# A change to a kernel

A Trainium2 kernel in raw Bass. Each change is traced through the code before it is run; then its result is given, and at the end why.

## The inputs

From the reference program:

~~~python
kernel_name = 'mk_perceiver_d2_seqx_r2_bd2e25'
~~~

The reference program's inputs, by name, type and shape:

~~~text
x: float32 [8, 64, 512]
ctx_768: float32 [8, 1601, 384]
mask_BxS_bf1: bool [8, 64]
mask_BxS2_bf1: bool [8, 1601]
L0_xattn_Wq: float32 [512, 512]
L0_xattn_Wk: float32 [384, 512]
L0_xattn_Wv: float32 [384, 512]
L0_xattn_Wout: float32 [512, 512]
L0_xattn_bout: float32 [512]
L0_attn_Wq: float32 [512, 512]
L0_attn_Wk: float32 [512, 512]
L0_attn_Wv: float32 [512, 512]
L0_ffn_router_weight: float32 [8, 512]
L0_ffn_router_bias: float32 [8]
L0_ffn_gate_up_proj: float32 [8, 512, 1024]
L0_ffn_gate_up_bias: float32 [8, 1024]
L0_ffn_down_proj: float32 [8, 512, 512]
L0_ffn_down_bias: float32 [8, 512]
L1_xattn_Wq: float32 [512, 128]
L1_xattn_Wk: float32 [384, 128]
L1_xattn_Wv: float32 [384, 512]
L1_xattn_W_film_in: float32 [512, 1024]
L1_xattn_b_film_in: float32 [1024]
L1_xattn_W_film_out: float32 [512, 1024]
L1_xattn_b_film_out: float32 [1024]
L1_xattn_g_norm_in: float32 [512]
L1_xattn_b_norm_in: float32 [512]
L1_xattn_g_norm_out: float32 [512]
L1_xattn_b_norm_out: float32 [512]
L1_xattn_g_ffn: float32 [512]
L1_xattn_b_ffn: float32 [512]
L1_xattn_W1: float32 [512, 2048]
L1_xattn_b1: float32 [2048]
L1_xattn_W2: float32 [2048, 512]
L1_xattn_b2: float32 [512]
L1_xattn_log_dt: float32 [512]
L1_xattn_A_re: float32 [512, 64]
L1_xattn_A_im: float32 [512, 64]
L1_xattn_C_re: float32 [512, 64]
L1_xattn_C_im: float32 [512, 64]
L1_xattn_D_skip: float32 [512]
L1_xattn_mod_gate: float32 []
L1_attn_Q: float32 [64, 512, 16]
L1_attn_K: float32 [64, 512, 16]
L1_attn_V: float32 [64, 512, 16]
L1_attn_W: float32 [512, 64, 16]
L1_ffn_W1: float32 [8, 512, 2048]
L1_ffn_b1: float32 [8, 2048]
L1_ffn_W2: float32 [8, 2048, 512]
L1_ffn_b2: float32 [8, 512]
L1_ffn_gate_W: float32 [512, 8]
L1_ffn_shared_W: float32 [512, 512]
L1_ffn_shared_b: float32 [512]
L1_ffn_gamma: float32 [512]
L1_ffn_beta: float32 [512]
~~~

## The kernel

This version passes the check below. Parts that the changes do not touch are left out, as marked.

~~~python
import math
from contextlib import ExitStack
from itertools import accumulate
import numpy as np
import concourse.bass as bass
from concourse import mybir
F32 = mybir.dt.float32
F32R = mybir.dt.float32r
U8 = mybir.dt.uint8
ALU = mybir.AluOpType
ACT = mybir.ActivationFunctionType
AXIS = mybir.AxisListType
P = 128
B, S, D = 8, 64, 512
TOK = B * S
TT = TOK // P
KC = D // P
# ... lines 18 to 25 left out
IDLE = 14
# ... lines 27 to 48 left out
        for semaphore in semaphores:
# ... lines 50 to 95 left out
class BlockNorm(Norm):
# ... lines 97 to 112 left out
    def shifts(self, pool, t):
        pool.wait_ge(self.rstd_ready, 2 * t + 3)
        self.core.nc.gpsimd.tensor_scalar(self.shift[:, t:t + 1], self.mv[:, t, 0:1], self.rstd[:, t:t + 1], -1.0,
                                          ALU.mult, ALU.mult).then_inc(self.shift_ready, 1)
    def act_rows(self, act, t):
        act.wait_ge(self.shift_ready, t + 1)
        self.core.nc.scalar.activation(self.normed[:, t, :], self.src[:, t, :], ACT.Identity, bias=self.shift[:, t:t + 1],
                                       scale=self.rstd[:, t:t + 1]).then_inc(self.normed_ready, 1)
    def scaled(self, dve, t):
        dve.wait_ge(self.mv_ready, t + 1)
        dve.wait_ge(self.rstd_ready, 2 * t + 3)
        self.core.nc.vector.tensor_scalar(self.normed[:, t, :], self.src[:, t, :], self.mv[:, t, 0:1], self.rstd[:, t:t + 1],
                                          ALU.subtract, ALU.mult).then_inc(self.normed_ready, 1)
def norm_stage(core, name, src, normed, normed_t, ident, gamma=None, beta=None, out=None, ahead=None):
    nc = core.nc
    with ExitStack() as ctx:
# ... lines 129 to 131 left out
        with nc.Block() as block:
# ... lines 133 to 147 left out
            if normed_t is not None:
                @block.tensor
                def _(pe):
                    for n in range(IDLE):
                        nc.tensor.transpose(tps[:, TT - 1, n % KC, :], ident[:, :], ident[:, :])
                    for t in range(TT):
                        pe.wait_ge(norm.normed_ready, norm.rows_ready(t))
                        for c in range(KC):
                            last = nc.tensor.transpose(tps[:, t, c, :], normed[:, t, c * P:(c + 1) * P], ident[:, :])
# ... lines 157 to 162 left out
def cross_attention_L0(core, normalise, hold, x, xn, xt, k, ident, w):
    nc = core.nc
    H, DH = 8, 64
    with ExitStack() as ctx:
# ... lines 167 to 243 left out
        with ExitStack() as c2:
# ... lines 245 to 273 left out
            with nc.Block() as block:
# ... lines 275 to 288 left out
                def _(pool):
                    nc.gpsimd.tensor_scalar(cxt[:, :, :, CTX:EVEN], ident[:, 0:2 * CC].rearrange("p (a c n) -> p a c n", a=2, n=1), 0.0, None,
                                            ALU.mult).then_inc(pad_ready, 1)
                    nc.gpsimd.tensor_scalar(cx[:, 0, :, CD:CD + 1], ident[:, 0:KT].rearrange("p (t n) -> p t n", n=1), 0.0, 1.0,
                                            ALU.mult, ALU.add).then_inc(pad_ready, 1)
                    nc.gpsimd.tensor_scalar(cx[:, 1, :, CD:CD + 1], ident[:, 0:KT].rearrange("p (t n) -> p t n", n=1), 0.0, None,
                                            ALU.mult).then_inc(pad_ready, 1)
                    nc.gpsimd.tensor_scalar(cx[:, :, :, CD + 1:WIDE], ident[:, 0:2 * KT].rearrange("p (a t n) -> p a t n", a=2, n=1), 0.0, None,
# ... lines 297 to 324 left out
                def _(pe):
# ... lines 326 to 340 left out
                    def turn(u, g):
# ... lines 342 to 346 left out
                        for t in range(a, b):
                            rows = P if t < KT - 1 else LAST
                            last = nc.tensor.transpose(t_ps[0:rows, g % 2, (t - a) * P:(t - a + 1) * P],
                                                       pr[:, t * P:t * P + rows], ident[:, :])
# ... lines 351 to 364 left out
                    def turn_out(u):
# ... lines 366 to 368 left out
                        for c in range(CC):
                            last = nc.tensor.transpose(ot_ps[:, c * P:(c + 1) * P], o[:, u % 2, c * P:(c + 1) * P],
                                                       ident[:, :])
# ... lines 372 to 511 left out
        with ExitStack() as c2:
# ... lines 513 to 521 left out
            with nc.Block() as block:
# ... lines 523 to 556 left out
                def _(dve):
# ... lines 558 to 561 left out
                    for t in range(TT):
# ... lines 563 to 568 left out
                        if 1 <= t < TT - 1:
                            norm.scaled(dve, t - 1)
                        if t == TT - 2:
                            norm.scaled(dve, t)
# ... lines 573 to 589 left out
def self_attention_L0(core, x, xn, ident, weights, norm, sent, back):
# ... lines 591 to 596 left out
    with ExitStack() as ctx:
# ... lines 598 to 607 left out
        ps = core.pb(ctx, "s0_ps", [P, 8, 512])
# ... lines 609 to 620 left out
        with nc.Block() as block:
# ... lines 622 to 633 left out
            def _(pe):
                for t in range(TT):
                    if t == TT - 1:
                        for n in range(IDLE):
                            nc.tensor.transpose(tps[:, t, n % KC, :], ident[:, :], ident[:, :])
                    pe.wait_ge(norm.normed_ready, t + 1)
                    for c in range(KC):
                        last = nc.tensor.transpose(tps[:, t, c, :], xn[:, t, c * P:(c + 1) * P], ident[:, :])
# ... lines 642 to 670 left out
                for t in range(TT):
                    pe.wait_ge(exp_ready, t + 1)
                    nc.tensor.transpose(ps[:, KC + t, P:2 * P], pr[:, t, :], ident[:, :]).then_inc(p_ready, 1)
# ... lines 674 to 678 left out
            def _(dve):
# ... lines 680 to 685 left out
                norm.scaled(dve, TT - 1)
# ... lines 687 to 760 left out
        self.before = core.sb(ctx, f"{name}_before", [P, P])
# ... lines 762 to 815 left out
def experts(core, name, x, xn, xt, acc, chosen, weights, shared, hidden, gated, normalise, sent, back, out, begun=None):
# ... lines 817 to 835 left out
    with ExitStack() as ctx:
# ... lines 837 to 867 left out
        ps = core.pb(ctx, f"{name}_ps", [P, 8, 512])
# ... lines 869 to 927 left out
        with nc.Block() as block:
# ... lines 929 to 957 left out
            def _(pe):
                def turn_norm(t):
                    pe.wait_ge(norm.normed_ready, t + 1)
                    for c in range(KC):
                        last = nc.tensor.transpose(tps[:, t, c, :], xn[:, t, c * P:(c + 1) * P], core.ident[:, :])
# ... lines 963 to 974 left out
                def idle(place, count):
                    for n in range(count):
                        nc.tensor.transpose(place[:, n % KC, :], core.ident[:, :], core.ident[:, :])
                if not begun:
                    idle(tps[:, TT - 1, :, :], IDLE)
# ... lines 980 to 992 left out
                else:
                    idle(x_ps, IDLE)
# ... lines 995 to 1020 left out
                def turn_rows():
                    for c in range(KC):
                        last = nc.tensor.transpose(x_ps[:, c, :], xr[:, c * P:(c + 1) * P], core.ident[:, :])
# ... lines 1024 to 1045 left out
                def gated_turn(e, t, fresh, q=1):
# ... lines 1047 to 1063 left out
                    for g in range(1, NG):
# ... lines 1065 to 1067 left out
                        if g == NG - 1:
                            if first:
                                idle(x_ps, IDLE)
# ... lines 1071 to 1101 left out
                def more_turn(e, t, n, q):
# ... lines 1103 to 1113 left out
                    for p in range(2):
                        pe.wait_ge(smooth, n * 2 + (p + 1))
                        for c in range(KC):
                            last = nc.tensor.transpose(ht_ps[:, p, c * P:(c + 1) * P], hr[:, p, c * P:(c + 1) * P], core.ident[:, :])
# ... lines 1118 to 1139 left out
            def _(dve):
# ... lines 1141 to 1150 left out
                if begun:
                    norm.feed(dve, TT - 1)
                    norm.scaled(dve, TT - 1)
# ... lines 1154 to 1486 left out
def self_attention_L1(core, x, ident, w, weights, norm):
# ... lines 1488 to 1498 left out
    with ExitStack() as ctx:
# ... lines 1500 to 1516 left out
        ps = core.pb(ctx, "s1_ps", [P, 8, 512])
# ... lines 1518 to 1528 left out
        with nc.Block() as block:
# ... lines 1530 to 1537 left out
            def _(pe):
# ... lines 1539 to 1567 left out
                def turn(u):
# ... lines 1569 to 1571 left out
                    for k in range(G):
                        last = nc.tensor.transpose(ps[:, t_bank[u % 2], k * P:(k + 1) * P], pr[:, u % AHEAD, k, :], ident[:, :])
# ... lines 1574 to 1677 left out
            def _(dve):
# ... lines 1679 to 1729 left out
                for u in range(U):
# ... lines 1731 to 1739 left out
                    if u >= NG + 2 and u % NG == 3:
                        norm.scaled(dve, u // NG - 1)
# ... lines 1742 to 1931 left out
def cross_attention_L1(core, normalise, hold, x, xn, xt, k, ident, w):
    with ExitStack() as aside:
        y = core.sb(aside, "x1_y", [P, TT, D], side="right")
        with ExitStack() as ctx:
# ... lines 1936 to 1938 left out
            top_attention(core, normalise, k, xn, xt, y, ct, spec_k, mix, ident, w)
# ... lines 1940 to 1945 left out
        after = AttentionWeights(core, hold, w, x, xn)
        feed_forward(core, x, xn, xt, y, ident, forward, after, norm)
    return after
def top_attention(core, normalise, k, xn, xt, c_t, ct, spec_k, mix, ident, w):
# ... lines 1950 to 1953 left out
    with ExitStack() as ctx:
# ... lines 1955 to 2017 left out
        with nc.Block() as block:
# ... lines 2019 to 2047 left out
            def _(pe):
# ... lines 2049 to 2120 left out
                def spectrum():
                    for c in range(KC):
                        last = nc.tensor.transpose(a_ps[0:S, c * P:(c + 1) * P], k[:, c, :], ident[:, :])
# ... lines 2124 to 2143 left out
                def body(b, after, later):
                    if b == 0:
                        pe.wait_ge(left_ready, HALVES)
                        for n in range(IDLE):
                            nc.tensor.transpose(a_ps[:, (n % KC) * P:(n % KC + 1) * P], ident[:, :], ident[:, :])
# ... lines 2149 to 2365 left out
        ps = core.pb(ctx, "mx_ps", [P, 8, 512])
# ... lines 2367 to 2468 left out
class Centred:
# ... lines 2470 to 2513 left out
    def act_rows(self, act, t):
        act.wait_ge(self.rstd_ready, t + 1)
        act.wait_ge(self.squares_ready, t + 1)
        self.core.nc.scalar.activation(self.normed[:, t, :], self.normed[:, t, :], ACT.Identity,
                                       scale=self.rstd[:, t:t + 1]).then_inc(self.normed_ready, 1)
# ... lines 2519 to 2535 left out
def mixing(core, forward, xs, y, spec_k, mix, scale, late, norm):
    nc = core.nc
    with ExitStack() as ctx:
        spec = core.sb(ctx, "mx_spec", [P, 2, 2, 2, D])
        ps = core.pb(ctx, "mx_ps2", [P, 8, 512])
        sp_ready, spec_ready, y_ready, scaled = core.sems(ctx, "mx", "sp_ready spec_ready y_ready scaled")
        with nc.Block() as block:
# ... lines 2543 to 2566 left out
            def _(dve):
                V = nc.vector
                def finish(t):
                    dve.wait_ge(y_ready, 4 * (t + 1))
                    V.tensor_tensor(y[:, t, :], ps[:, 4 + t, :], scale[:, t, :], ALU.mult).then_inc(scaled, 1)
                    dve.wait_ge(scaled, t + 1)
# ... lines 2573 to 2576 left out
                            dve.wait_ge(sp_ready, 4 * t + 2 * a + k + 1)
                            if t >= 2:
                                dve.wait_ge(y_ready, 4 * (t - 1))
                            V.tensor_tensor(spec[:, t % 2, k, a, :], ps[:, 2 * k + a, :], spec_k[:, a, :], ALU.mult).then_inc(spec_ready, 1)
                    if t >= 1:
                        finish(t - 1)
                finish(TT - 1)
            @block.scalar
            def _(act):
                norm.act_total(act, 0)
                norm.act_total(act, 1)
                norm.act_squares(act, 0)
                norm.act_squares(act, 1)
            @block.gpsimd
            def _(pool):
                norm.pool_half(pool)
                for t in range(2):
                    norm.pool_minus(pool, t)
                for t in range(2):
                    norm.pool_rstd(pool, t)
class ForwardWeights:
    def __init__(self, core, ctx, w, turned):
        self.w = w
        self.w1 = core.sb(ctx, "ff_w1", [P, KC, 2048], side="right")
        self.w2 = turned[:, :, :, :].rearrange("p a c n -> p (a c n)")[:, 0:2048 // P * D].rearrange("p (c n) -> p c n", n=D)
        self.b1 = core.sb(ctx, "ff_b1", [P, 2048 // P], side="right")
        bias = core.sb(ctx, "ff_b2", [P, D], side="right")
        spare = turned[:, :, :, :].rearrange("p a c n -> p (a c n)")[:, 2048 // P * D:2048 // P * D + 2 * D].rearrange("p (c n) -> p c n", n=D)
        self.rows = (bias[:, :], spare[:, 0, :], spare[:, 1, :])
        self.columns = core.sb(ctx, "ff_columns", [P, 2, KC], side="right")
        self.w1_in, self.w2_in, self.r_in = core.sems(ctx, "ffw", "w1_in w2_in r_in")
    def load_up(self, sp):
        w = self.w
        sp.dma_start(self.w1[:, :, :], w["L1_xattn_W1"].rearrange("(c p) n -> p c n", p=P)).then_inc(self.w1_in, 16)
        sp.dma_start(self.b1[:, :], w["L1_xattn_b1"]).then_inc(self.w1_in, 16)
        sp.dma_start(self.columns[:, 0, :], w["L1_xattn_g_ffn"]).then_inc(self.w1_in, 16)
        sp.dma_start(self.columns[:, 1, :], w["L1_xattn_b_ffn"]).then_inc(self.w1_in, 16)
    def load_down(self, sp):
        w = self.w
        sp.dma_start(self.w2[:, :, :], w["L1_xattn_W2"].rearrange("(c p) n -> p c n", p=P)).then_inc(self.w2_in, 16)
        for n, k in enumerate(("b2", "g_norm_out", "b_norm_out")):
            sp.dma_start(self.rows[n], bcast(w[f"L1_xattn_{k}"])).then_inc(self.r_in, 16)
def feed_forward(core, x, xn, xt, y, ident, forward, after, norm):
    nc = core.nc
    FC, R = 2048 // P, after.R
    LATE = R
    PARTS = ((0, 0), (1, 0), (0, 1))
    w1, w2, b1, rows, columns = forward.w1, forward.w2, forward.b1, forward.rows, forward.columns
    with ExitStack() as ctx:
        xs, w1s = after.xs, after.ws
        w2s = core.sb(ctx, "ff_w2s", [P, R, 2, D], F32R)
        h = core.sb(ctx, "ff_h", [P, 2, TOK])
        hs = core.sb(ctx, "ff_hs", [P, R, 2, TOK], F32R)
        ps = core.pb(ctx, "ff_ps", [P, 8, 512])
        out = BlockNorm(core, ctx, "n7", y, xn)
        t_ready, xv_ready, xh_ready, xl_ready, w1h_ready, w1l_ready, w2h_ready, w2l_ready, up_ready, g_ready, hh_ready, hl_ready, \
            down_ready, a_ready, b_ready, y_done, shifted, x_done, turn_ready, nh_ready, nl_ready = core.sems(
                ctx, "ff", "t_ready xv_ready xh_ready xl_ready w1h_ready w1l_ready w2h_ready w2l_ready up_ready g_ready hh_ready "
                "hl_ready down_ready a_ready b_ready y_done shifted x_done turn_ready nh_ready nl_ready")
        a_bank, u_bank = 0, 4
        tps = ps[:, 0:TT, :].rearrange("p t (c n) -> p t c n", c=KC)
        next_bank = 6
        following = after.norm
        def first(n):
            return w1[:, :, n * P:(n + 1) * P] if n < FC else after.tile(n - FC)
        def turned(t):
            return ps[:, next_bank + t % 2, :].rearrange("p (c n) -> p c n", c=KC)
        with nc.Block() as block:
            @block.sync
            def _(sp):
                after.load(sp)
            @block.gpsimd
            def _(pool):
                norm.pool_minus(pool, TT - 2)
                norm.pool_rstd(pool, TT - 2)
                norm.pool_rstd(pool, TT - 1)
                out.begin(pool)
                following.begin(pool)
                out.deviation(pool, 0)
                for t in range(TT):
# ... lines 2657 to 2663 stand in the diff
                    pe.wait_ge(w1l_ready, n + 1)
                    if n >= 2:
                        pe.wait_ge(g_ready, n - 1)
                    for c in range(KC):
                        for p, q in PARTS:
                            if n == 0:
                                pe.wait_ge((xh_ready, xl_ready)[q], c + 1)
                            last = nc.tensor.matmul(ps[:, u_bank + n % 2, :], w1s[:, n % R, p, c, :], xs[:, q, c, :],
                                                    start=(c == 0 and p + q == 0), stop=(c == KC - 1 and q == 1))
                    last.then_inc(up_ready, 1)
                def down(n, t):
                    for p, q in PARTS:
                        last = nc.tensor.matmul(ps[:, a_bank + t, :], hs[:, n % R, p, t * P:(t + 1) * P], w2s[:, n % R, q, :],
                                                start=(n == 0 and p + q == 0), stop=(n == FC - 1 and q == 1))
                    return last
                def turn_next(t):
                    pe.wait_ge(following.normed_ready, t + 1)
                    if t >= 2:
                        pe.wait_ge(nl_ready, t - 1)
                    for c in range(KC):
                        last = nc.tensor.transpose(turned(t)[:, c, :], xn[:, t, c * P:(c + 1) * P], ident[:, :])
                    last.then_inc(turn_ready, 1)
                for t in range(TT):
                    if t == TT - 1:
                        for n in range(IDLE):
                            nc.tensor.transpose(tps[:, t, n % KC, :], ident[:, :], ident[:, :])
                    norm.wait(pe, t)
                    for c in range(KC):
                        last = nc.tensor.transpose(tps[:, t, c, :], xn[:, t, c * P:(c + 1) * P], ident[:, :])
                    last.then_inc(t_ready, 1)
                up(0)
                for n in range(FC - LATE):
                    up(n + 1)
                    pe.wait_ge(w2l_ready, n + 1)
                    pe.wait_ge(hl_ready, n + 1)
                    for t in range(TT):
                        last = down(n, t)
                    last.then_inc(down_ready, 1)
                for n in range(FC - LATE + 1, FC):
                    up(n)
                for t in range(TT):
                    for n in range(FC - LATE, FC):
                        if t == 0:
                            pe.wait_ge(w2l_ready, n + 1)
                            pe.wait_ge(hl_ready, n + 1)
# ... lines 2709 to 2717 stand in the diff
                def first_high(n):
                    if n >= R:
                        act.wait_ge(up_ready, n - R + 1)
                    if n == FC:
                        act.wait_ge(after.in_q, 16)
                    nc.scalar.copy(w1s[:, n % R, 0, :, :], first(n)).then_inc(w1h_ready, 1)
                def second_high(n):
                    if n >= R:
                        act.wait_ge(down_ready, n - R + 1)
                    nc.scalar.copy(w2s[:, n % R, 0, :], w2[:, n, :]).then_inc(w2h_ready, 1)
                norm.act_rows(act, 0)
                norm.act_rows(act, 1)
                norm.act_total(act, TT - 2)
                act.wait_ge(forward.w1_in, 64)
                act.wait_ge(forward.w2_in, 16)
                first_high(0)
                norm.act_squares(act, TT - 2)
                first_high(1)
                norm.act_rows(act, TT - 2)
                second_high(0)
                second_high(1)
                first_high(2)
                for c in range(KC):
                    act.wait_ge(xv_ready, c + 1)
                    nc.scalar.copy(xs[:, 0, c, :], xt[:, c, :]).then_inc(xh_ready, 1)
                for n in range(FC):
                    act.wait_ge(up_ready, n + 1)
                    if n >= 2:
                        act.wait_ge(hl_ready, n - 1)
                    nc.scalar.activation(h[:, n % 2, :], ps[:, u_bank + n % 2, :], ACT.Gelu, bias=b1[:, n:n + 1]).then_inc(g_ready, 1)
                    act.wait_ge(g_ready, n + 1)
                    if n >= R:
                        act.wait_ge(down_ready, n - R + 1)
                    nc.scalar.copy(hs[:, n % R, 0, :], h[:, n % 2, :]).then_inc(hh_ready, 1)
                    first_high(n + 3)
                    if n + 2 < FC:
# ... lines 2754 to 2760 stand in the diff
            def _(dve):
                V = nc.vector
                def first_low(n):
                    dve.wait_ge(w1h_ready, n + 1)
                    V.tensor_tensor(w1s[:, n % R, 1, :, :], first(n), w1s[:, n % R, 0, :, :].bitcast(F32),
                                    ALU.subtract).then_inc(w1l_ready, 1)
                def second_low(n):
                    dve.wait_ge(w2h_ready, n + 1)
                    V.tensor_tensor(w2s[:, n % R, 1, :], w2[:, n, :], w2s[:, n % R, 0, :].bitcast(F32),
                                    ALU.subtract).then_inc(w2l_ready, 1)
                def x_value(c):
                    V.tensor_scalar(xt[:, c, :].rearrange("p (t n) -> p t n", t=TT), tps[:, :, c, :], columns[:, 0, c:c + 1],
                                    columns[:, 1, c:c + 1], ALU.mult, ALU.add).then_inc(xv_ready, 1)
                def x_low(c):
                    dve.wait_ge(xh_ready, c + 1)
                    V.tensor_tensor(xs[:, 1, c, :], xt[:, c, :], xs[:, 0, c, :].bitcast(F32), ALU.subtract).then_inc(xl_ready, 1)
                norm.last_statistics(dve)
                dve.wait_ge(forward.w1_in, 64)
                first_low(0)
                norm.last_row(dve)
                first_low(1)
                second_low(0)
                dve.wait_ge(t_ready, TT)
                x_value(0)
                for c in range(1, KC):
                    x_value(c)
                    x_low(c - 1)
                x_low(KC - 1)
                second_low(1)
                first_low(2)
                dve.wait_ge(forward.r_in, 48)
                for n in range(FC):
                    dve.wait_ge(hh_ready, n + 1)
                    V.tensor_tensor(hs[:, n % R, 1, :], h[:, n % 2, :], hs[:, n % R, 0, :].bitcast(F32), ALU.subtract).then_inc(hl_ready, 1)
                    first_low(n + 3)
                    if n + 2 < FC:
                        second_low(n + 2)
                    if n < TT:
                        V.tensor_tensor(y[:, n, :], y[:, n, :], rows[0], ALU.add).then_inc(b_ready, 1)
                    elif n < 2 * TT:
                        V.tensor_tensor(x[:, n - TT, :], x[:, n - TT, :], rows[2], ALU.add).then_inc(b_ready, 1)
                first_low(FC + R - 1)
                dve.wait_ge(b_ready, 2 * TT)
                def block_out(t):
                    dve.wait_ge(a_ready, t + 1)
                    V.tensor_tensor(y[:, t, :], y[:, t, :], ps[:, a_bank + t, :], ALU.add).then_inc(y_done, 1)
                    dve.wait_ge(y_done, t + 1)
                    out.feed(dve, t)
                    dve.wait_ge(out.mv_ready, t + 1)
                    V.scalar_tensor_tensor(xn[:, t, :], y[:, t, :], out.mv[:, t, 0:1], rows[1],
                                           ALU.subtract, ALU.mult).then_inc(shifted, 1)
                def block_next(t):
                    dve.wait_ge(shifted, t + 1)
                    dve.wait_ge(out.rstd_ready, 2 * t + 3)
                    V.scalar_tensor_tensor(x[:, t, :], xn[:, t, :], out.rstd[:, t:t + 1], x[:, t, :], ALU.mult, ALU.add).then_inc(x_done, 1)
                    dve.wait_ge(x_done, t + 1)
                    following.feed(dve, t)
                def next_low(t):
                    dve.wait_ge(nh_ready, t + 1)
# ... lines 2820 to 2831 stand in the diff
        x = core.sb(ctx, "x", [P, TT, D])
        xn = core.sb(ctx, "xn", [P, TT, D])
        xt = core.sb(ctx, "xt", [P, KC, TOK])
        k = core.sb(ctx, "k", [P, KC, S])
        ident = core.ident = core.sb(ctx, "ident", [P, P])
        x_in, = core.sems(ctx, "io", "x_in")
        sent = nc.dram_tensor("sent", (TILES * P, D), F32, kind="Internal").ap()
        back = nc.dram_tensor("back", (TILES * P + P, D), F32, kind="Internal").ap()
        with nc.Block() as block:
            @block.sync
            def _(sp):
                sp.dma_start(x[:, :, :], w["x"].rearrange("(t p) n -> p t n", p=P)).then_inc(x_in, 16)
                sp.dma_start(ident[:, :], w["ident"]).then_inc(x_in, 16)
                sp.wait_ge(x_in, 32)
        def norm(name):
            return lambda ahead=None: norm_stage(core, name, x, xn, xt, ident, ahead=ahead)
        with ExitStack() as hold:
            weights, norm_s0 = cross_attention_L0(core, norm("n0"), hold, x, xn, xt, k, ident, w)
            self_attention_L0(core, x, xn, ident, weights, norm_s0, sent, back)
        moe_L0(core, x, xn, xt, w, sent, back)
        core.clear()
        with ExitStack() as hold:
            weights = cross_attention_L1(core, norm("n3"), hold, x, xn, xt, k, ident, w)
            norm_e1 = BlockNorm(core, ctx, "e1_n", x, xn, side="right")
            self_attention_L1(core, x, ident, w, weights, norm_e1)
        core.clear()
        moe_L1(core, x, xn, xt, w, norm_e1, sent, back, out)
    core.clear()
def laid_out(inputs):
    a = {k: np.asarray(v) for k, v in inputs.items()}
    evens_first = np.concatenate([np.arange(0, D, 2), np.arange(1, D, 2)])
    token = np.arange(P)
    same = token[:, None] // S == token[None, :] // S
    ahead = token[None, :] - token[:, None]
    theta = (np.float32(10000.0) ** (np.float32(-2.0) * np.arange(D // 2, dtype=np.float32) / np.float32(D))).astype(np.float32)
    angle = theta[:, None] * (np.arange(TOK) % S).astype(np.float32)[None, :]
    per_head = lambda m: m.transpose(1, 2, 0).reshape(D, -1)
    w = {
        "x": a["x"].reshape(TOK, D),
        "ctx": a["ctx_768"],
        "ctxT": np.ascontiguousarray(a["ctx_768"].transpose(0, 2, 1)),
        "ident": np.eye(P, dtype=np.float32),
        "L0_xattn_Wq": a["L0_xattn_Wq"],
        "L0_xattn_WkT": np.ascontiguousarray(a["L0_xattn_Wk"].T),
        "L0_xattn_Wv": a["L0_xattn_Wv"],
        "L0_xattn_Wout": a["L0_xattn_Wout"],
        "L0_xattn_bout": a["L0_xattn_bout"],
        "L0_attn_Wq": a["L0_attn_Wq"][evens_first].T,
        "L0_attn_Wk": a["L0_attn_Wk"][evens_first].T,
        "L0_attn_Wv": a["L0_attn_Wv"].T,
        "rope_cos": np.cos(angle),
        "rope_sin": np.sin(angle),
        "mask_L0": np.where(same & (ahead <= 1), 0.0, NEG).astype(np.float32),
        "mask_L1": np.where(same & (ahead <= 0), 0.0, NEG).astype(np.float32),
        "L0_ffn_router_weight": a["L0_ffn_router_weight"].T,
        "L0_ffn_router_bias": a["L0_ffn_router_bias"],
        "L0_ffn_gate_up_proj": a["L0_ffn_gate_up_proj"],
        "L0_ffn_gate_up_bias": a["L0_ffn_gate_up_bias"].reshape(EXPERTS, -1, P).transpose(0, 2, 1),
        "L0_ffn_down_proj": a["L0_ffn_down_proj"],
        "L0_ffn_down_bias": a["L0_ffn_down_bias"],
        "L1_attn_Q": per_head(a["L1_attn_Q"]),
        "L1_attn_K": per_head(a["L1_attn_K"]),
        "L1_attn_V": per_head(a["L1_attn_V"]),
        "L1_attn_W": a["L1_attn_W"].transpose(2, 1, 0).reshape(-1, D),
        "L1_ffn_b1": a["L1_ffn_b1"].reshape(EXPERTS, -1, P).transpose(0, 2, 1),
        "L1_ffn_b1_rows": a["L1_ffn_b1"].reshape(EXPERTS, 2, 2, 512).transpose(0, 2, 1, 3),
        "mask_x": a["mask_BxS_bf1"].reshape(1, TOK).view(np.uint8),
        "mask_ctx": a["mask_BxS2_bf1"].view(np.uint8),
        "before": (token[:, None] < token[None, :]).astype(np.float32),
        "numbers": np.tile(np.arange(1, P + 1, dtype=np.float32), (P, 1)),
        "final_wide": np.stack([token + 1, token + 1 + P], axis=1).astype(np.float32),
        "final_narrow": np.stack([token + 1, np.where(token < S, token + 1 + P, -TOK)], axis=1).astype(np.float32),
        "two_eyes": np.tile(np.eye(S, dtype=np.float32), (2, 1)),
        "L1_xattn_WkT": a["L1_xattn_Wk"].T,
        "L1_xattn_mod_gate": a["L1_xattn_mod_gate"].reshape(1, 1),
        **{k: a[k] for k in ("L1_ffn_W1", "L1_ffn_W2", "L1_ffn_b2", "L1_ffn_gate_W", "L1_ffn_shared_W", "L1_ffn_shared_b",
                             "L1_ffn_gamma", "L1_ffn_beta")},
        **{f"L1_xattn_{k}": a[f"L1_xattn_{k}"] for k in (
            "Wq", "Wv", "W_film_in", "b_film_in", "W_film_out", "b_film_out", "g_norm_in", "b_norm_in", "g_norm_out",
            "b_norm_out", "W1", "W2", "b2", "A_re", "A_im", "C_re", "C_im", "D_skip")},
# ... lines 2912 to 2926 left out
~~~

## The check

Each version is built for the chip and then run in the instruction-level simulator with its race detector on. The run must end, and the outputs must be finite and agree with the reference within bounds. A version can fail by a data race, a semaphore race, a deadlock, NaN or inf, wrong values, a read of memory that it has not written, or a refusal by the build. The simulator fills memory that was never written with NaN and refuses most reads of bytes that still belong to an earlier tile.

## Change 1, to the kernel above

~~~diff
--- before.py
+++ after.py
@@ -2657,7 +2657,8 @@
                     if t + 1 < TT:
                         out.deviation(pool, t + 1)
                     following.deviation(pool, t)
-                    following.shifts(pool, t)
+                    if t + 1 < TT:
+                        following.shifts(pool, t)
             @block.tensor
             def _(pe):
                 def up(n):
@@ -2709,9 +2710,8 @@
                         last = down(n, t)
                     last.then_inc(a_ready, 1)
                 for t in range(TT):
-                    for n in range(IDLE):
-                        if t == TT - 1:
-                            nc.tensor.transpose(ps[:, u_bank, (n % KC) * P:(n % KC + 1) * P], ident[:, :], ident[:, :])
+                    for n in range(IDLE if t > 0 else 0):
+                        nc.tensor.transpose(ps[:, u_bank, (n % KC) * P:(n % KC + 1) * P], ident[:, :], ident[:, :])
                     turn_next(t)
             @block.scalar
             def _(act):
@@ -2754,7 +2754,8 @@
                         second_high(n + 2)
                 first_high(FC + R - 1)
                 for t in range(TT):
-                    following.act_rows(act, t)
+                    if t + 1 < TT:
+                        following.act_rows(act, t)
                     act.wait_ge(turn_ready, t + 1)
                     nc.scalar.copy(xs[:, 0, :, t * P:(t + 1) * P], turned(t)).then_inc(nh_ready, 1)
             @block.vector
@@ -2820,12 +2821,15 @@
                     here = xs[:, :, :, t * P:(t + 1) * P]
                     V.tensor_tensor(here[:, 1, :, :], turned(t), here[:, 0, :, :].bitcast(F32), ALU.subtract).then_inc(nl_ready, 1)
                 block_out(0)
-                block_next(0)
                 for t in range(1, TT):
                     block_out(t)
-                    block_next(t)
-                    next_low(t - 1)
-                next_low(TT - 1)
+                    block_next(t - 1)
+                block_next(TT - 1)
+                next_low(0)
+                next_low(1)
+                following.scaled(dve, TT - 1)
+                for t in range(2, TT):
+                    next_low(t)
 def build_program(nc, w, out):
     with ExitStack() as ctx:
         core = Core(nc, ctx)
~~~

### Trace

1. The hunks, in order.
 - Pool: `following.shifts(pool, t)` now runs for t = 0..2 only. It touches `shift`, `shift_ready`.
 - PE: 14 idle transposes into `ps[:, u_bank, ...]` (bank 4) now precede `turn_next(t)` for t = 1, 2, 3, where before only t = 3 had them.
 - ACT: `following.act_rows(act, t)` runs for t = 0..2. It touches `xn`, `normed_ready`. The wait on `turn_ready` and the copy still run for every t.
 - DVE: `block_next` lags `block_out` by one trip, `next_low` moves behind all of them, and `following.scaled(dve, TT - 1)` is new. It touches `xn[:, 3, :]`, `normed_ready`, `mv_ready`, `rstd_ready`, `nl_ready`. TT = 512 / 128 = 4.

2. Pool hunk. `shifts` waits on `rstd_ready` at 2t+3 and adds 1 to `shift_ready`, so that semaphore now ends at 3. The reader in this block is `act.wait_ge(self.shift_ready, t + 1)`, with values 1, 2, 3 for t = 0..2. No one here waits for 4. `scaled` takes `mv[:, t, 0:1]` and `rstd[:, t:t + 1]` and needs no `shift`. This closes.

3. PE hunk. Does the idle write into bank 4 meet a reader? Bank `u_bank + n % 2` is 4 for even n; the last Gelu that reads it is n = 14. Before the first idle transpose at t = 1, PE has passed `pe.wait_ge(hl_ready, n + 1)` for n = 15, that is 16. The low part for n = 15 waits for `hh_ready` 16, and ACT waits `g_ready` n+1 before each high copy, so Gelu 14 is complete. `turned` uses banks 6 and 7, and the sums being read by `block_out` are in banks 0..3. `range(IDLE if t > 0 else 0)` is 14 or 0, and columns stay within 512. This closes.

4. DVE order, written out: out0; out1, next0; out2, next1; out3, next2; next3; low0, low1; scaled3; low2, low3. Can the block part stall?
 - `block_out(t)` waits `a_ready` t+1, from PE's late downs, which depend on nothing after them.
 - `block_next(t)` waits `shifted` t+1, already issued by DVE, and `out.rstd_ready` 2t+3, from `out.deviation(pool, t)`.
 - Pool runs out.dev0, then out.dev1, following.dev0, shifts0, out.dev2, following.dev1, and so on. out.dev(t+1) needs block_out(t+1), which now precedes block_next(t), so Pool is fed in the order it asks. The body of `deviation` is left out; its name and place give the statistics of row t.
 No cycle appears.

5. The tail as a possible deadlock. turn0 needs `normed_ready` 1 (act_rows 0). ACT copies, giving `nh_ready` 1. act_rows 1, turn1, copy1 give `nh_ready` 2. low0 and low1 then run and give `nl_ready` 1 and 2. turn2 needs `nl_ready` 1 and `normed_ready` 3. turn3 needs `nl_ready` 2 and `normed_ready` 4. scaled3 follows low1 and waits for `mv_ready` 4 (next3's feed, already issued) and `rstd_ready` 9 (following.dev3). ACT's copy2 waits `turn_ready` 3, copy3 waits 4; low2 and low3 wait `nh_ready` 3 and 4. Everything has a supplier that does not wait on it. No deadlock.

6. The bytes of the new DVE write. `scaled` writes `xn[:, 3, :]`, last read by block_next(3) on DVE as `xn[:, t, :]`. DVE then does `dve.wait_ge(x_done, t + 1)`, so that read has completed. Its source `x[:, 3, :]` was written by the same instruction, covered by the same wait. Operands are SBUF fp32 with two `[P, 1]` fp32 scalars, legal for VectorE. `mv_ready` 4 and `rstd_ready` 9 cover the scalars. This closes.

7. `normed_ready` now has two incrementing engines: ACT for rows 0, 1, 2 and DVE for row 3. PE uses a count: `pe.wait_ge(following.normed_ready, t + 1)`. Which increments can meet each value?
 - t = 0 and t = 1: scaled3 comes after low1, and `next_low(1)` opens with a wait for `nh_ready` 2. copy1 waits `turn_ready` 2, so turn0 and turn1 have passed. Their waits can only have been met by ACT.
 - t = 2: PE waits for 3. The count stands at 2. Candidates are act_rows 2 on ACT and scaled3 on DVE.

8. Is act_rows 2 ordered before scaled3? ACT issues it after copy1, and it waits for `shift_ready` 3. DVE reaches scaled3 after low1, which is released by copy1's `nh_ready` 2. So both branch from the same event, copy1, on two engines. scaled3's own waits are `mv_ready` 4, supplied by DVE, and `rstd_ready` 9, where the only printed work lies on Pool (`following.deviation(pool, 3)`). Pool issues shifts2 before that, but this orders only the supply of `shift`, not ACT's use of it. The Trainium skill (architecture page) states that engines run in parallel and synchronise only through semaphores. No printed wait on DVE names the completion of act_rows 2; low2, which would imply it through `nh_ready` 3, stands after scaled3.

9. Consequence for turn2. If scaled3 completes first, `normed_ready` reaches 3 and PE transposes `xn[:, 2, :]` while ACT may still be writing it. The other wait in `turn_next(2)`, `nl_ready` 1, does not help: it is met by low0, earlier than either increment. Timing may favour ACT, since low1 sits before scaled3 on DVE, but timing is not an order.

10. Does another place that mixes engines rely on the bare count? `norm_stage` waits for `norm.rows_ready(t)` and this block's Centred norm uses `norm.wait(pe, t)`; both bodies are left out, but neither call is a bare t+1. `turn_next` kept the bare t+1. The suspicion stands.

11. Remaining places. t = 3: 4 requires all four increments, so turn3 is sound. low t reads `turned(t)` after `nh_ready` t+1, behind `turn_ready`; turn2 overwrites bank 6 after `nl_ready` 1, and low0 itself follows copy0. These close.

12. Weighing. Deadlock, bank reuse and operand legality close. The fault is the wait for 3 on `normed_ready`, which either ACT's act_rows 2 or DVE's scaled3 can meet, with nothing ordering the two. The possible early read of `xn[:, 2, :]` follows from the same hole, but the ambiguous wait is the root and holds on every schedule, while the values probably come out right in the simulated timing. The forecast is a semaphore race reported on `normed_ready`, with a data race as the second reading.

Verdict before the run: it fails with a semaphore race (chance of passing: 8 in 100).

### Result

The version failed with a semaphore race.

~~~text
SemaphoreRace: DVE (I-13783) increments semaphore 253:n8_normed_ready from 3 to 4 and is not ordered after PE (I-13358)'s wait for it >= 3, which can be met by Activation (I-13575) (incremented it to 3) and also by this update: on hardware the wait may pass after either.
~~~

## Trying a fix

Step 8 found this fault. In the message, DVE (I-13783) is `following.scaled(dve, TT - 1)`, raising `n8_normed_ready` from 3 to 4; PE (I-13358) is `turn_next(2)`'s wait for 3; Activation (I-13575) is `act_rows` for row 2. DVE must first wait for ACT's three increments.

~~~diff
--- before.py
+++ after.py
@@ -2828,4 +2828,5 @@
                 next_low(0)
                 next_low(1)
+                dve.wait_ge(following.normed_ready, TT - 1)
                 following.scaled(dve, TT - 1)
                 for t in range(2, TT):
~~~

Before `scaled` only ACT raises the semaphore, so DVE's wait for 3 counts exactly rows 0, 1 and 2. The increment to 4 is then ordered after those that PE's wait for 3 counts. `act_rows` 2 follows copy 1 and needs `shift_ready` 3, neither of which depends on this wait, so no cycle arises. `next_low(2)` stays behind `scaled`. The remaining risk is a hidden fault in unprinted bodies. Chance of passing: 91 in 100.

The patched version passed the check.

The pass confirms that DVE's wait for 3 orders its increment and closes no circle; the patched version was not run on a chip. It cures the fault rather than quieting the check, and keeps every line of the change. It gives up only the overlap of `following.scaled(dve, TT - 1)` with ACT's row 2. No run tested the other hunks alone.

## Why change 1 failed

The message names the missing order after PE's wait; the rule is that an increment that a `>=` wait did not count, and that could meet it in place of a counted one, must be ordered after that wait, or after the increments that it counted. The patch supplies the second order. Before the change ACT alone, in row order, incremented this semaphore in the block, so each count named one row. A chip could be harmed: engines synchronise only through semaphores (the Trainium skill, architecture page), so PE could transpose `xn[:, 2, :]` before ACT has written it.

The trace in hindsight. The forecast was right. Step 8 decided it, and step 7's counts hold.

One clause of step 9 is unsupported: low0 precedes DVE's scaled3, but nothing orders it before ACT's `act_rows` 2, so `nl_ready` 1 need not be met "earlier than either increment". The conclusion stands, because `nl_ready` 1 is always met by the time scaled3 runs.

Steps 4, 5 and 8 rest partly on the left-out body of `deviation`, and step 10 on those of `rows_ready` and `norm.wait`; the message confirms the verdict without them. It leaves the value of `xn[:, 2, :]` open. The second reading, an early read of that row, is the same hole; in the patched version the wait for `normed_ready` 3 on DVE closes it. That the patched version passed settles the deadlock doubt for this order of DVE work.

To carry over. When one row of a counted stage moves to another engine but keeps the same semaphore, check for every wait value that the new engine's increment is ordered after the waits meant for the earlier rows, or after the increments that those waits count.
